# A change to a kernel

A Trainium2 kernel in raw Bass. Each change is traced through the code before it is run; then its result is given, and at the end why.

## The inputs

The reference program's inputs, by name, type and shape:

~~~text
L0_attn_x: float32 [4, 1024, 128]
L0_attn_Wq: float32 [128, 128]
L0_attn_bq: float32 [128]
L0_attn_Wk: float32 [128, 128]
L0_attn_bk: float32 [128]
L0_attn_Wv: float32 [128, 128]
L0_attn_bv: float32 [128]
L0_ffn_Wqkv: float32 [6, 128, 3072]
L0_ffn_q_scale: float32 [6, 64]
L0_ffn_k_scale: float32 [6, 64]
L0_ffn_Wo: float32 [6, 1024, 128]
L0_ffn_ln_g: float32 [6, 128]
L0_ffn_ln_b: float32 [6, 128]
L0_ffn_W1: float32 [6, 128, 682]
L0_ffn_b1: float32 [6, 682]
L0_ffn_W2: float32 [6, 341, 128]
L0_ffn_b2: float32 [6, 128]
L0_c: float32 [4, 128]
L0_wmod: float32 [128, 768]
~~~

## The kernel

This version passes the check below. Parts that the changes do not touch are left out, as marked.

~~~python
from contextlib import ExitStack
import concourse.bass as bass
from concourse import mybir
F32 = mybir.dt.float32
BF16 = mybir.dt.bfloat16
F32R = mybir.dt.float32r
ALU = mybir.AluOpType
ACT = mybir.ActivationFunctionType
AX = mybir.AxisListType
P = 128
B, S, D = 4, 1024, 128
DEPTH, HEADS, DH, WIN = 6, 16, 64, 32
INNER = HEADS * DH
DFF = int(D * 4 * 2 / 3)
QK_SCALE = 8.0
TOK = B * S
TILES = TOK // P
TPB = S // P
OCT = 8
PAIRS = OCT // 2
UPT = HEADS // OCT
UNITS = TILES * UPT
UNROLL = 4 * UPT
TPI = UNROLL // UPT
STEPS = DEPTH * UNITS
KEYS = 2 * WIN
PITCH = S + 1
HIST = 1
CH = 3
CW = [P, P, DFF - 2 * P]
BLK = 512
BLOCKS = TOK // BLK
NEG = -1.0e30
LNEPS = 1e-5
PARTS = ((0, 0), (0, 1), (1, 0))
RN_SCALE = 256.0
FFN_BANKS = (4, 6, 7)
SECTIONS = ((0, 0), (1, 0), (0, 1), (1, 1), (2, 0), (2, 1))
HALF = 2 * P
NORMS = ((0, 0), (1, 0), (0, 1), (2, 0), (1, 1), (3, 0), (2, 1), (3, 1))
NORM_AT = {bw: n for n, bw in enumerate(NORMS)}
def block_at(step, place):
    b = step // UNROLL - 2
    return b if step % UNROLL == place and 0 <= b < DEPTH * BLOCKS else None
def renewed_at(step, place):
    layer = (step - place) // UNITS
    return layer if (step - place) % UNITS == 0 and 0 < layer < DEPTH else None
def is_unit(n):
    return 0 <= n < STEPS
def build(nc, x, w_attn, b_qk, b_v, Wqkv, Wo, W1, W2, cols, b1_cols, gains, c_t, wmod, rot_tab, out):
    ctx = ExitStack()
    with ctx:
        def sb(name, shape, dt=F32):
            return ctx.enter_context(nc.sbuf_tensor(name, shape, dt))
        def sem(name):
            return ctx.enter_context(nc.semaphore(name))
        psum = ctx.enter_context(nc.psum_tensor("psum", [P, 8, 512], F32))
        bank = [psum[:, i, :] for i in range(8)]
# ... lines 59 to 77 left out
        sq = sb("sq", [P, 2 * OCT, DH])
        yT = sq[:, :, :].rearrange("p h d -> p (h d)").rearrange("p (h n) -> p h n", n=BLK)
        clamp_c = sb("clamp_c", [P, 2, B])
        rot_raw = sb("rot_raw", [P, TPB, 2, 2, DH])
        rot = sb("rot", [P, TPI, 2, 2, DH])
        qk_gain = sb("qk_gain", [P, DEPTH, 2, 2, DH])
        wqkv = sb("wqkv", [P, 3, INNER])
        whi = sb("whi", [P, 3, INNER], F32R)
        wlo = sb("wlo", [P, 3, INNER], F32R)
        wparts = (whi, wlo)
        wo = sb("wo", [P, INNER // P, D])
        wo_next = sb("wo_next", [P, INNER // P, D])
        w1 = sb("w1", [P, 2 * DFF])
        w2 = sb("w2", [P, CH, D])
        b1_col = sb("b1_col", [P, DEPTH, 2, CH])
# ... lines 93 to 100 left out
        xparts = (xhi, xlo)
# ... lines 102 to 104 left out
        ssg = sb("ssg", [P, 2 * OCT])
        lnss = sb("lnss", [P, 2 * OCT])
        rnorm = sb("rnorm", [P, 2 * OCT])
        qks = sb("qks", [P, 2 * OCT, DH])
        qkr = sb("qkr", [P, 2, 2 * OCT, DH])
        qbd = sb("qbd", [P, PAIRS, 4, 2, WIN])
        kT = sb("kT", [P, HEADS // 2, WIN + 2 * P])
        nmax = sb("nmax", [P, OCT])
        sdiff = sb("sdiff", [P, OCT, KEYS])
        prob = sb("prob", [P, 2, OCT, KEYS])
        psumr = sb("psumr", [P, 2, 2, OCT])
        probn = sb("probn", [P, OCT, KEYS])
        probT = sb("probT", [P, PAIRS, P])
        vtok = sb("vtok", [P, 2, UPT, OCT * DH])
        vsh = sb("vsh", [P, 2, UPT, OCT * DH])
        vwin = (vsh, vtok)
        aoT = sb("aoT", [P, 2, HEADS // 2, P])
        fst6 = sb("fst6", [P, TPI, 6])
        fmv = sb("fmv", [P, TPI, 2])
        fvar = sb("fvar", [P, TPI])
# ... lines 125 to 129 left out
        xn = sq[:, :, :].rearrange("p h d -> p (h d)").rearrange("p (t d) -> p t d", d=D)
        qkr_flat = qkr[:, :, :, :].rearrange("p s h d -> p (s h d)")
        yout = qkr_flat[:, 8 * D:16 * D].rearrange("p (h a d) -> p h a d", a=4, d=D)
        hT, qT, kgT = (x_mid[:, i * INNER:(i + 1) * INNER] for i in range(3))
        vg = vsh[:, 0, :, :].rearrange("p o n -> p (o n)").rearrange("p (t d) -> p t d", d=D)
        pg = work[:, :, :, :].rearrange("p h b d -> p h (b d)")
        pgT = yout[:, :, :, :].rearrange("p h a d -> p (h a) d")
        gmax = sb("gmax", [P, 2, 2])
        gsum = sb("gsum", [P, 2, 2])
        names = """xhi_ready projq_ready projk_ready x_first x_in small_in const_in gain_in ones_ready id_zero id_ready mask_ready pad_ready
            silu_step silu_ready wide_ready modp_ready mod_ready gap_ready clamp_step
            gst_step gmv_ready gve_step grstd_ready gxn_ready gtr_ready gh_ready gq_ready gqk_ready gv_ready gvt_step gvs_ready
            gs_ready gm_step gm_ready ge_ready gt_ready gte_a gte_d go_ready gri_step gx_ready gout_ready
            wqkv_in wo_in w1_in w2_in
            sqq_ready sqk_ready ssq_ready ssk_ready sg_ready ln_ready rn_ready rotq_ready rotk_ready add_ready qkr_ready trq_ready trk_ready seed_ready bits_set
            q_ready qk_ready sim_ready max_ready sub_ready p_ready pt_ready pts_ready vp_ready vs_ready pv_ready
            ri_ready aot_ready wo_ready x_mid_ready rot_made wo_moved pn_ready xs_ready w_hi w_lo sum_ready
            f_x f_t1 f_st f_mv f_ln f_rs f_no f_t2 f_xnT f_gate f_a f_gel f_u f_y f_out
            y_ready y_tr yo_ready y_sent""".split()
        s = {n: sem(n) for n in names}
        xsh_in = [sem(f"xsh_in{h}") for h in range(2)]
        vsh_in = [sem(f"vsh_in{k}") for k in range(2 * UPT)]
        block = ctx.enter_context(nc.Block())
        def need(eng, what, value):
            if value > 0:
                eng.wait_ge(s[what], value)
        @block.sync
        def _(sp):
            for b in range(B):
                sp.dma_start(xtok[:, b * TPB:(b + 1) * TPB, :],
                             x[b].rearrange("(t p) d -> p t d", p=P)).then_inc(s["x_in" if b else "x_first"], 16)
            sp.dma_start(wqkv[:, :, :].rearrange("p k n -> p (k n)"), Wqkv[0]).then_inc(s["wqkv_in"], 16)
            sp.dma_start(wo[:, :, :].rearrange("p k n -> p (k n)"), Wo[0]).then_inc(s["wo_in"], 16)
            sp.dma_start(w1[:, :], W1[0]).then_inc(s["w1_in"], 16)
            sp.dma_start(w2[:, :, :].rearrange("p k n -> p (k n)"), W2[0]).then_inc(s["w2_in"], 16)
            def x_half(n):
                if not is_unit(n) or n % 4:
                    return
                k = n // 4
                if n == 0:
                    sp.wait_ge(s["gout_ready"], 2)
                if n == UNROLL:
                    sp.wait_ge(s["gout_ready"], 2 * B)
                need(sp, "xs_ready", k)
                need(sp, "f_out", n // UNROLL - BLOCKS + 1)
                tile = n // UPT % TILES
                col = tile * P + tile // TPB + HIST
                sp.dma_start(xsh[0:64, k % 2, :], xs_in[0:64, col:col + HALF]).then_inc(xsh_in[k % 2], 16)
                sp.dma_start(xsh[64:P, k % 2, :], xs_in[64:P, col - 1:col - 1 + HALF]).then_inc(xsh_in[k % 2], 16)
            def values_shifted(n):
                if not is_unit(n):
                    return
                tp, oc = n // UPT % 2, n % UPT
                need(sp, "vs_ready", n + 1)
                need(sp, "pv_ready", n - 3)
                sp.dma_start(vsh[WIN:P, tp, oc, :], vtok[0:P - WIN, tp, oc, :]).then_inc(vsh_in[n % 4], 16)
                sp.dma_start(vsh[0:WIN, tp, oc, :], vtok[P - WIN:P, 1 - tp, oc, :]).then_inc(vsh_in[n % 4], 16)
            def ffn_fetched(b):
                if b is None:
                    return
                if b == 0:
                    sp.wait_ge(s["pad_ready"], 1)
                need(sp, "x_mid_ready", b * TPI + TPI)
                need(sp, "f_t2", b)
                col = b % BLOCKS * BLK + b % BLOCKS // 2 + 1
                sp.dma_start(ff_x[0:64], x_mid[0:64, col:col + BLK]).then_inc(s["f_x"], 16)
                sp.dma_start(ff_x[64:P], x_mid[64:P, col - 1:col - 1 + BLK]).then_inc(s["f_x"], 16)
            for step in range(STEPS + 2 * UNROLL):
                x_half(step)
                ffn_fetched(block_at(step, 1))
                values_shifted(step - 4)
            out_v = out.rearrange("b (k t p) d -> (b k) p t d", t=4, p=P)
            for i in range(BLOCKS // 2):
                for h in range(2):
                    sp.wait_ge(s["yo_ready"], i * 2 + h + 1)
                    sp.dma_start(out_v[i * 2 + h], yout[:, h, :, :]).then_inc(s["y_sent"], 16)
            sp.wait_ge(s["y_sent"], 16 * BLOCKS)
        @block.gpsimd
        def _(pool):
# ... lines 209 to 213 left out
            pool.tensor_copy(ident_bf[:, :], ident[:, :]).then_inc(s["id_ready"], 1)
            pool.memset(minus_half[:, :], -0.5).then_inc(s["ones_ready"], 1)
            pool.memset(xs_in[:, 0:B * PITCH:PITCH], 0.0)
            pool.memset(kT[:, :, 0:WIN], 0.0)
            pool.memset(qbd[:, :, :, :, :], 0.0)
            pool.memset(vtok[:, 1, :, :], 0.0)
            pool.memset(keep[:, 0:1], 0.0)
            pool.memset(keep[:, 1:2], 1.0)
            pool.memset(ssq[:, :, 1], 1e-24)
# ... lines 223 to 234 left out
            pool.wait_ge(s["ones_ready"], 1)
            def global_inverse(n):
                pool.wait_ge(s["gmv_ready"], n + 1)
                pool.tensor_tensor(vare[:, :], mv[:, :, 1], eps_row[:, :], ALU.add).then_inc(s["gve_step"], 1)
                pool.wait_ge(s["gve_step"], n + 1)
                pool.tensor_tensor(rstd[:, :], vare[:, :], minus_half[:, :], ALU.pow).then_inc(s["grstd_ready"], 1)
            def weights_low(layer, k):
                w, oc = SECTIONS[k]
                part = (slice(None), w, slice(oc * 512, oc * 512 + 512))
                pool.wait_ge(s["w_hi"], layer * len(SECTIONS) + k + 1)
                pool.tensor_tensor(wlo[part], wqkv[part], whi[part].bitcast(F32), ALU.subtract).then_inc(s["w_lo"], 1)
            global_inverse(0)
            for k in range(len(SECTIONS)):
                weights_low(0, k)
            for n in range(1, 2 * B):
                global_inverse(n)
            pool.wait_ge(s["go_ready"], B * TPB)
            pool.memset(x_mid[:, 0:B * PITCH:PITCH], 0.0).then_inc(s["pad_ready"], 1)
            def rotated(n):
                if not is_unit(n):
                    return
                need(pool, "rotq_ready", n + 1)
                need(pool, "rotk_ready", n + 1)
                need(pool, "qkr_ready", n)
                pool.tensor_tensor(qks[:, :, :], rcos, rsin, ALU.add).then_inc(s["add_ready"], 1)
            def normed(n):
                if not is_unit(n):
                    return
                need(pool, "add_ready", n + 1)
                need(pool, "rn_ready", n + 1)
                need(pool, "trk_ready", n - 1)
                pool.tensor_tensor(qkr[:, n % 2, :, :], qks[:, :, :], rnorm[:, :].unsqueeze(2).to_broadcast([P, 2 * OCT, DH]),
                                   ALU.mult).then_inc(s["qkr_ready"], 1)
            def probabilities(n):
                if not is_unit(n):
                    return
                need(pool, "ri_ready", n + 1)
                need(pool, "pt_ready", n)
                pool.tensor_tensor(probn[:, :, :], prob[:, n % 2, :, :], psumr[:, n % 2, 1, :].unsqueeze(2).to_broadcast([P, OCT, KEYS]),
                                   ALU.mult).then_inc(s["pn_ready"], 1)
            def x_low(n):
                if not is_unit(n) or n % 4:
                    return
                h = n // 4 % 2
                part = (slice(None), slice(2 * h, 2 * h + 2), slice(None))
                pool.wait_ge(s["xhi_ready"], n // 4 + 1)
                pool.tensor_tensor(xlo[part], xsh[:, h, :].rearrange("p (a n) -> p a n", n=P), xhi[part].bitcast(F32),
                                   ALU.subtract).then_inc(s["xs_ready"], 1)
            def rotary_gains(n):
                if not is_unit(n) or n % UPT:
                    return
                tile, layer = n // UPT, n // UNITS
                need(pool, "rotk_ready", n - 6)
                pool.tensor_tensor(rot[:, tile % TPI, :, :, :].rearrange("p k n d -> p (k n d)"),
                                   rot_raw[:, tile % TPB, :, :, :].rearrange("p k n d -> p (k n d)"),
                                   qk_gain[:, layer, :, :, :].rearrange("p k n d -> p (k n d)"), ALU.mult).then_inc(s["rot_made"], 1)
            def low_renewed(layer, *sections):
                if layer is None:
                    return
                for k in sections:
                    weights_low(layer, k)
            pool.wait_ge(s["gain_in"], 16 * 2)
            for step in range(STEPS + 2 * UNROLL):
                low_renewed(renewed_at(step, -1), 0, 1)
                low_renewed(renewed_at(step, 0), 2, 3)
                low_renewed(renewed_at(step, 2), 4)
                low_renewed(renewed_at(step, 3), 5)
                rotary_gains(step)
                x_low(step)
                probabilities(step - 5)
                rotated(step - 1)
                normed(step - 1)
        @block.scalar
        def _(act):
# ... lines 309 to 311 left out
            act.dma_start(wa[:, :, :], w_attn).then_inc(s["small_in"], 16)
            act.dma_start(bqk_col[:, :], b_qk).then_inc(s["small_in"], 16)
            act.dma_start(bv_row[:, :], b_v.to_broadcast([P, D])).then_inc(s["small_in"], 16)
            act.dma_start(rot_raw[:, :, :, :, :], rot_tab).then_inc(s["gain_in"], 16)
            act.dma_start(qk_gain[:, :, :, :, :].rearrange("p l a b d -> p (l a b d)"),
                          gains.to_broadcast([P, DEPTH * 4 * DH])).then_inc(s["gain_in"], 16)
            act.dma_start(vec_cols[:, :, :], cols).then_inc(s["const_in"], 16)
            act.dma_start(b1_col[:, :, :, :], b1_cols).then_inc(s["const_in"], 16)
# ... lines 320 to 324 left out
            def normed_first(b):
                for half in range(2):
                    act.wait_ge(s["gtr_ready"], NORM_AT[b, 0] * 2 + half + 1)
                    act.activation(hT[:, half * 512:half * 512 + 512], bank[half], ACT.Identity, scale=mod_col[:, 1, b:b + 1],
                                   bias=mod_col[:, 0, b:b + 1]).then_inc(s["gh_ready"], 1)
            def normed_second(b, half):
                act.wait_ge(s["gtr_ready"], NORM_AT[b, 1] * 2 + half + 1)
                col = b * PITCH + HIST + half * 512
                act.activation(xs_in[:, col:col + 512], bank[5 if b == B - 1 and half else 7], ACT.Identity,
                               scale=mod_col[:, 4, b:b + 1], bias=mod_col[:, 3, b:b + 1]).then_inc(s["gout_ready"], 1)
            def projected(b, n):
                dst = (qT, kgT)[n // 2]
                act.wait_ge(s["gq_ready"], b * 4 + n + 1)
                act.activation(dst[:, n % 2 * 512:n % 2 * 512 + 512], bank[2 + n], ACT.Identity,
                               bias=bqk_col[:, n // 2:n // 2 + 1]).then_inc(s["gqk_ready"], 1)
# ... lines 340 to 348 left out
            def turned_global(b, i):
                n = b * TPB + i
                act.wait_ge(s["gt_ready"], n + 1)
                act.wait_ge(s["go_ready"], n)
                act.activation(pgT[:, 0:4, :], bank[4].rearrange("p (a n) -> p a n", a=4), ACT.Copy).then_inc(s["gte_a"], 1)
            def weights_high(layer, k):
                w, oc = SECTIONS[k]
                part = (slice(None), w, slice(oc * 512, oc * 512 + 512))
                act.wait_ge(s["wqkv_in"], (layer + 1) * 16)
                need(act, ("projq_ready", "projk_ready", "vp_ready")[w], layer * UNITS - 1 + oc)
                act.activation(whi[part], wqkv[part], ACT.Copy).then_inc(s["w_hi"], 1)
            normed_first(0)
            for n in range(4):
                projected(0, n)
            for b in range(B):
# ... lines 364 to 366 left out
                for i in range(TPB):
# ... lines 368 to 372 left out
                        turned_global(b, i + 1)
                    if i in (2, 3) and b:
                        normed_second(b - 1, i - 2)
                    if i in (1, 2, 3) and b == 0:
                        weights_high(0, 2 * i - 2)
                        weights_high(0, 2 * i - 1)
                    if i == 7 and b + 1 < B:
                        for n in range(4):
                            projected(b + 1, n)
            for half in range(2):
                normed_second(B - 1, half)
            def attended(n):
                if not is_unit(n):
                    return
                tp, oc = n // UPT % 2, n % UPT
                need(act, "pv_ready", n + 1)
                need(act, "wo_ready", n // UPT - 1)
                act.activation(aoT[:, tp, oc * PAIRS:(oc + 1) * PAIRS, :].rearrange("p a (h n) -> p a h n", h=2),
                               psum[:, 6:8, 0:256].rearrange("p h (a n) -> p a h n", n=64), ACT.Copy).then_inc(s["aot_ready"], 1)
# ... lines 392 to 408 left out
            def square(n, w):
                if not is_unit(n):
                    return
                need(act, ("projq_ready", "projk_ready")[w], n + 1)
                need(act, ("ssq_ready", "ssk_ready")[w], n)
                act.activation(sq[:, w * OCT:(w + 1) * OCT, :], bank[w].rearrange("p (h n) -> p h n", n=DH),
                               ACT.Square).then_inc(s[("sqq_ready", "sqk_ready")[w]], 1)
# ... lines 416 to 423 left out
            def probabilities_turned(n):
                if not is_unit(n):
                    return
                need(act, "pt_ready", n + 1)
                need(act, "pv_ready", n)
                act.activation(probT[:, :, :], bank[4].rearrange("p (a n) -> p a n", a=PAIRS), ACT.Copy).then_inc(s["pts_ready"], 1)
            def values(n):
                if not is_unit(n):
                    return
                need(act, "vp_ready", n + 1)
                if n >= 2:
                    act.wait_ge(vsh_in[(n - 2) % 4], ((n - 2) // 4 + 1) * 32)
                act.activation(vtok[:, n // UPT % 2, n % UPT, :], bank[5], ACT.Copy).then_inc(s["vs_ready"], 1)
# ... lines 437 to 446 left out
            def mask_seeded(n):
                if not is_unit(n):
                    return
                if n == 0:
                    act.wait_ge(s["bits_set"], 1)
                need(act, "sub_ready", n)
                entry = 1 if n // UPT % TPB else 0
                act.activation(bank[3].rearrange("p (a k) -> p a k", a=PAIRS),
                               mask[:, entry:entry + 1, :, :].rearrange("p a b k -> p a (b k)").to_broadcast([P, PAIRS, 2 * KEYS]),
                               ACT.Copy).then_inc(s["seed_ready"], 1)
            def exponential(n):
                if not is_unit(n):
                    return
                need(act, "sub_ready", n + 1)
                need(act, "pn_ready", n - 1)
                act.activation(prob[:, n % 2, :, :], sdiff[:, :, :], ACT.Exp).then_inc(s["p_ready"], 1)
            def ffn_inverse(b):
                if b is None:
                    return
                act.wait_ge(s["f_mv"], b + 1)
                act.activation(fvar[:, :], fmv[:, :, 1], ACT.Ln, bias=eps_row[:, 0:1]).then_inc(s["f_ln"], 1)
                act.wait_ge(s["f_ln"], b + 1)
                need(act, "f_no", b)
                act.activation(frstd[:, :], fvar[:, :], ACT.Exp, scale=-0.5).then_inc(s["f_rs"], 1)
# ... lines 471 to 478 left out
            def ffn_gates(b):
                if b is None:
                    return
                act.preload_act_table(ACT.Gelu)
                for ch in range(CH):
                    w = CW[ch]
                    act.wait_ge(s["f_gate"], b * CH + ch + 1)
                    act.activation(gel[0:w, ch, :], bank[FFN_BANKS[ch]][0:w, :], ACT.Gelu,
                                   bias=b1_col[0:w, b // BLOCKS, 1, ch:ch + 1]).then_inc(s["f_gel"], 1)
                act.preload_act_table_set("natural_log_exp_and_others")
            def weights_fetched(layer):
                if layer is None:
                    return
                act.wait_ge(s["w_lo"], layer * len(SECTIONS))
                need(act, "wo_moved", layer - 1)
                act.dma_start(wqkv[:, :, :].rearrange("p k n -> p (k n)"), Wqkv[layer]).then_inc(s["wqkv_in"], 16)
                act.dma_start(wo_next[:, :, :].rearrange("p k n -> p (k n)"), Wo[layer]).then_inc(s["wo_in"], 16)
            def high_renewed(layer, *sections):
                if layer is None:
                    return
                for k in sections:
                    weights_high(layer, k)
            def output_renewed(layer):
                if layer is None:
                    return
                act.wait_ge(s["wo_in"], layer * 16 + 16)
                act.wait_ge(s["wo_ready"], layer * TILES)
                act.activation(wo[:, :, :], wo_next[:, :, :], ACT.Copy).then_inc(s["wo_moved"], 1)
            def ffn_renewed(layer):
                if layer is None:
                    return
                act.wait_ge(s["f_y"], layer * BLOCKS)
                act.dma_start(w1[:, :], W1[layer]).then_inc(s["w1_in"], 16)
                act.dma_start(w2[:, :, :].rearrange("p k n -> p (k n)"), W2[layer]).then_inc(s["w2_in"], 16)
            act.wait_ge(s["const_in"], 16 * 2)
            act.preload_act_table_set("natural_log_exp_and_others")
            for step in range(STEPS + 2 * UNROLL):
                weights_fetched(renewed_at(step, -8))
                output_renewed(renewed_at(step, 6))
                high_renewed(renewed_at(step, -1), 0, 1)
                high_renewed(renewed_at(step, 0), 2, 3)
                high_renewed(renewed_at(step, 2), 4)
                high_renewed(renewed_at(step, 3), 5)
                ffn_renewed(renewed_at(step, 15))
                mask_seeded(step - 3)
                ffn_inverse(block_at(step, 2))
# ... lines 525 to 537 left out
        def _(pe):
# ... lines 539 to 549 left out
            def norm_turn(b, which, half):
                n = NORM_AT[b, which]
                out = bank[half]
                if which:
                    out = bank[5 if b == B - 1 and half else 7]
                    if half == 0:
                        pe.wait_ge(s["gvt_step"], 2 * min(b + 2, B))
                        pe.wait_ge(s["gout_ready"], 2 * b)
                    elif b < B - 1:
                        pe.wait_ge(s["gout_ready"], 2 * b + 1)
                pe.wait_ge(s["gxn_ready"], n + 1)
                for i in range(4):
                    mm = pe.transpose(out[:, i * P:(i + 1) * P], xn[:, half * 4 + i, :], ident[:, :])
                mm.then_inc(s["gtr_ready"], 1)
            def project_global(b, k):
                pe.wait_ge(s["gh_ready"], b * 2 + 2)
                for n in (2 * k, 2 * k + 1):
                    pe.matmul(bank[2 + n], wa[:, k, :], hT[:, n % 2 * 512:n % 2 * 512 + 512], start=True, stop=True).then_inc(s["gq_ready"], 1)
# ... lines 568 to 627 left out
                norm_turn(B - 1, 1, half)
            def project(out, n, w):
                ti, oc = n // UPT % TPI, n % UPT
                if n % UNITS < UPT:
                    pe.wait_ge(s["w_lo"], n // UNITS * len(SECTIONS) + ((0, 1), (2, 3), (4, 5))[oc if w < 2 else 2][w if w < 2 else oc] + 1)
                for k, (xp, wp_) in enumerate(PARTS):
                    mm = pe.matmul(out, xparts[xp][:, ti, :], wparts[wp_][:, w, oc * 512:(oc + 1) * 512], start=(k == 0), stop=(k == 2))
                return mm
            def projection(n, w):
                if not is_unit(n):
                    return
                if n % 4 == 0:
                    pe.wait_ge(s["xs_ready"], n // 4 + 1)
                need(pe, ("rotq_ready", "rotk_ready")[w], n)
                project(bank[w], n, w).then_inc(s[("projq_ready", "projk_ready")[w]], 1)
            def scores(n):
                if not is_unit(n):
# ... lines 645 to 683 left out
            def value_projection(n):
                if not is_unit(n):
                    return
                need(pe, "vs_ready", n)
                if n % 2:
                    need(pe, "x_mid_ready", (n - 4 + 1) // UPT)
                project(bank[5], n, 2).then_inc(s["vp_ready"], 1)
# ... lines 691 to 708 left out
            def output(n):
# ... lines 710 to 713 left out
                need(pe, "vs_ready", min(n + 4, STEPS))
                need(pe, "x_mid_ready", tile)
                if tile % TILES == 0:
                    pe.wait_ge(s["wo_moved"] if tile else s["wo_in"], tile // TILES if tile else 16)
                for k in range(HEADS // 2):
                    mm = pe.matmul(bank[5][:, 0:P], wo[:, k, :], aoT[:, tp, k, :],
                                   start=(k == 0), stop=(k == HEADS // 2 - 1))
                mm.then_inc(s["wo_ready"], 1)
            def ffn_tokens(b):
                if b is None:
# ... lines 724 to 796 left out
        def _(dve):
# ... lines 798 to 861 left out
            def row_max(b, i):
                n = b * TPB + i
                dve.wait_ge(s["gs_ready"], n + 1)
                dve.tensor_reduce(gmax[:, i % 2, 0:1], psum[:, i % 2 * 2:i % 2 * 2 + 2, :], AX.XY, ALU.max, negate=True).then_inc(s["gm_step"], 1)
                dve.wait_ge(s["gm_step"], n + 1)
                dve.tensor_scalar(gmax[:, i % 2, 1:2], gmax[:, i % 2, 0:1], float(D) ** -0.5, None, ALU.mult).then_inc(s["gm_ready"], 1)
            def turned_global(b, i):
                n = b * TPB + i
                dve.wait_ge(s["gt_ready"], n + 1)
                dve.wait_ge(s["go_ready"], n)
                dve.tensor_copy(pgT[:, 4:8, :], bank[5].rearrange("p (a n) -> p a n", a=4)).then_inc(s["gte_d"], 1)
            def inverse_global(b, i):
                n = b * TPB + i
                dve.wait_ge(s["ge_ready"], n + 1)
                if n >= 2:
                    dve.wait_ge(s["gx_ready"], n - 1)
                dve.reciprocal(gsum[:, i % 2, 1:2], gsum[:, i % 2, 0:1]).then_inc(s["gri_step"], 1)
            def updated(b, i):
                n = b * TPB + i
                dve.wait_ge(s["gri_step"], n + 1)
                dve.wait_ge(s["go_ready"], n + 1)
                xt = xtok[:, n, :]
                dve.scalar_tensor_tensor(out=xt, in0=bank[6][:, 0:D], scalar=gsum[:, i % 2, 1:2], in1=xt,
                                         op0=ALU.mult, op1=ALU.add).then_inc(s["gx_ready"], 1)
# ... lines 886 to 915 left out
            def square_sum(n, w):
                if not is_unit(n):
                    return
                need(dve, ("sqq_ready", "sqk_ready")[w], n + 1)
                need(dve, "sg_ready", n)
                dve.tensor_reduce(ssq[:, w * OCT:(w + 1) * OCT, 0], sq[:, w * OCT:(w + 1) * OCT, :], AX.X,
                                  ALU.add).then_inc(s[("ssq_ready", "ssk_ready")[w]], 1)
            def guarded(n):
                if not is_unit(n):
                    return
                need(dve, "ssq_ready", n + 1)
                need(dve, "ssk_ready", n + 1)
                need(dve, "ln_ready", n)
                dve.tensor_reduce(ssg[:, :], ssq[:, :, :], AX.X, ALU.max).then_inc(s["sg_ready"], 1)
            def rotation(n, w):
                if not is_unit(n):
                    return
                H = DH // 2
                ti = n // UPT % TPI
                need(dve, "rot_made", n // UPT + 1)
                need(dve, ("sqq_ready", "sqk_ready")[w], n + 1)
                need(dve, "add_ready", n)
                x3 = bank[w].rearrange("p (h d) -> p h d", d=DH)
                def table(k, lo, size):
                    return rot[:, ti, k, w, lo:lo + size].unsqueeze(1).to_broadcast([P, OCT, size])
# ... lines 941 to 952 left out
            def probability_sum(n):
                if not is_unit(n):
                    return
                need(dve, "p_ready", n + 1)
                need(dve, "pn_ready", n - 1)
                dve.tensor_reduce(psumr[:, n % 2, 0, :], prob[:, n % 2, :, :], AX.X, ALU.add).then_inc(s["sum_ready"], 1)
            def inverse_sum(n):
                if not is_unit(n):
                    return
                need(dve, "sum_ready", n + 1)
                dve.reciprocal(psumr[:, n % 2, 1, :], psumr[:, n % 2, 0, :]).then_inc(s["ri_ready"], 1)
            def row_maximum(n):
                if not is_unit(n):
                    return
                need(dve, "sim_ready", n + 1)
                dve.tensor_reduce(nmax[:, :], bank[3].rearrange("p (a k) -> p a k", k=KEYS), AX.X, ALU.max,
                                  negate=True).then_inc(s["max_ready"], 1)
            def below_maximum(n):
                if not is_unit(n):
                    return
                need(dve, "max_ready", n + 1)
                need(dve, "p_ready", n)
                dve.tensor_tensor(sdiff[:, :, :], bank[3].rearrange("p (a k) -> p a k", k=KEYS),
                                  nmax[:, :].unsqueeze(2).to_broadcast([P, OCT, KEYS]), ALU.add).then_inc(s["sub_ready"], 1)
# ... lines 977 to 1047 left out
    half = np.arange(0, DH, 2, dtype=f)
# ... lines 1049 to 1060 left out
def kernel(**inputs):
# ... lines 1062 to 1073 left out
    data = {
        "x": a["x"],
        "w_attn": _np.stack([a["Wq"], a["Wk"], a["Wv"]], 1),
        "b_qk": _np.stack([a["bq"], a["bk"]], 1),
        "b_v": a["bv"].reshape(1, D),
        "Wqkv": a["Wqkv"],
        "Wo": a["Wo"].reshape(DEPTH, INNER // P, P, D).transpose(0, 2, 1, 3).reshape(DEPTH, P, INNER),
        "W1": a["W1"],
        "W2": w2.reshape(DEPTH, CH, P, D).transpose(0, 2, 1, 3).reshape(DEPTH, P, CH * D),
# ... lines 1083 to 1091 left out
    for name, v in data.items():
        v = _np.ascontiguousarray(v)
        arrays[name + "_dram"] = v
        args.append(nc.dram_tensor(name + "_dram", v.shape, _mybir.dt.from_np(v.dtype), kind="ExternalInput").ap())
    o = nc.dram_tensor("out_0_dram", (B, S, D), F32, kind="ExternalOutput").ap()
# ... lines 1097 to 1100 left out
~~~

## The check

Each version is built for the chip and then run in the instruction-level simulator with its race detector on. The run must end, and the outputs must be finite and agree with the reference within bounds. A version can fail by a data race, a semaphore race, a deadlock, NaN or inf, wrong values, a read of memory that it has not written, or a refusal by the build. The simulator fills memory that was never written with NaN and refuses most reads of bytes that still belong to an earlier tile.

## Change 1, to the kernel above

~~~diff
--- before.py
+++ after.py
@@ -36,6 +36,8 @@
 RN_SCALE = 256.0
 FFN_BANKS = (4, 6, 7)
 SECTIONS = ((0, 0), (1, 0), (0, 1), (1, 1), (2, 0), (2, 1))
+SECTION_AT = {wo: k for k, wo in enumerate(SECTIONS)}
+PIECES = len(SECTIONS) // 2
 HALF = 2 * P
 NORMS = ((0, 0), (1, 0), (0, 1), (2, 0), (1, 1), (3, 0), (2, 1), (3, 1))
 NORM_AT = {bw: n for n, bw in enumerate(NORMS)}
@@ -52,6 +54,9 @@
     with ctx:
         def sb(name, shape, dt=F32):
             return ctx.enter_context(nc.sbuf_tensor(name, shape, dt))
+        def shared(name, shape):
+            with nc.sbuf_tensor(name, shape, F32) as t:
+                return t
         def sem(name):
             return ctx.enter_context(nc.semaphore(name))
         psum = ctx.enter_context(nc.psum_tensor("psum", [P, 8, 512], F32))
@@ -78,15 +83,10 @@
         sq = sb("sq", [P, 2 * OCT, DH])
         yT = sq[:, :, :].rearrange("p h d -> p (h d)").rearrange("p (h n) -> p h n", n=BLK)
         clamp_c = sb("clamp_c", [P, 2, B])
-        rot_raw = sb("rot_raw", [P, TPB, 2, 2, DH])
-        rot = sb("rot", [P, TPI, 2, 2, DH])
-        qk_gain = sb("qk_gain", [P, DEPTH, 2, 2, DH])
-        wqkv = sb("wqkv", [P, 3, INNER])
-        whi = sb("whi", [P, 3, INNER], F32R)
-        wlo = sb("wlo", [P, 3, INNER], F32R)
-        wparts = (whi, wlo)
+        rot = sb("rot", [P, TPB, 2, 2, DH])
+        wfetch = shared("wfetch", [P, len(SECTIONS), 2, 512])
+        wparts = sb("wparts", [P, len(SECTIONS), 2, 512], F32R)
         wo = sb("wo", [P, INNER // P, D])
-        wo_next = sb("wo_next", [P, INNER // P, D])
         w1 = sb("w1", [P, 2 * DFF])
         w2 = sb("w2", [P, CH, D])
         b1_col = sb("b1_col", [P, DEPTH, 2, CH])
@@ -105,20 +105,12 @@
         ssg = sb("ssg", [P, 2 * OCT])
         lnss = sb("lnss", [P, 2 * OCT])
         rnorm = sb("rnorm", [P, 2 * OCT])
-        qks = sb("qks", [P, 2 * OCT, DH])
         qkr = sb("qkr", [P, 2, 2 * OCT, DH])
-        qbd = sb("qbd", [P, PAIRS, 4, 2, WIN])
-        kT = sb("kT", [P, HEADS // 2, WIN + 2 * P])
         nmax = sb("nmax", [P, OCT])
         sdiff = sb("sdiff", [P, OCT, KEYS])
-        prob = sb("prob", [P, 2, OCT, KEYS])
         psumr = sb("psumr", [P, 2, 2, OCT])
         probn = sb("probn", [P, OCT, KEYS])
-        probT = sb("probT", [P, PAIRS, P])
-        vtok = sb("vtok", [P, 2, UPT, OCT * DH])
         vsh = sb("vsh", [P, 2, UPT, OCT * DH])
-        vwin = (vsh, vtok)
-        aoT = sb("aoT", [P, 2, HEADS // 2, P])
         fst6 = sb("fst6", [P, TPI, 6])
         fmv = sb("fmv", [P, TPI, 2])
         fvar = sb("fvar", [P, TPI])
@@ -130,6 +122,22 @@
         xn = sq[:, :, :].rearrange("p h d -> p (h d)").rearrange("p (t d) -> p t d", d=D)
         qkr_flat = qkr[:, :, :, :].rearrange("p s h d -> p (s h d)")
         yout = qkr_flat[:, 8 * D:16 * D].rearrange("p (h a d) -> p h a d", a=4, d=D)
+        with ExitStack() as early:
+            rot_raw = early.enter_context(nc.sbuf_tensor("rot_raw", [P, TPB, 2 * 2 * DH], F32))
+            qk_gain = early.enter_context(nc.sbuf_tensor("qk_gain", [P, DEPTH, 2 * 2 * DH], F32))
+            wraw = early.enter_context(nc.sbuf_tensor("wraw", [P, 2, 2, 512], F32))
+            rstage = shared("rstage", [P, 2, TPB, 2 * 2 * DH])
+            wstage = early.enter_context(nc.sbuf_tensor("wstage", [P, 2, 2, 2, 512], F32R))
+        vtok = sb("vtok", [P, 2, UPT, OCT * DH])
+        vwin = (vsh, vtok)
+        kT = sb("kT", [P, HEADS // 2, WIN + 2 * P])
+        qbd = sb("qbd", [P, PAIRS, 4, 2, WIN])
+        aoT = sb("aoT", [P, 2, HEADS // 2, P])
+        qks = sb("qks", [P, 2 * OCT, DH])
+        prob = sb("prob", [P, 2, OCT, KEYS])
+        probT = sb("probT", [P, PAIRS, P])
+        wsplit = nc.dram_tensor("wsplit", (DEPTH - 1, len(SECTIONS), P, 2 * 512), F32, kind="Internal").ap()
+        rsplit = nc.dram_tensor("rsplit", (DEPTH - 1, P, TPB * 2 * 2 * DH), F32, kind="Internal").ap()
         hT, qT, kgT = (x_mid[:, i * INNER:(i + 1) * INNER] for i in range(3))
         vg = vsh[:, 0, :, :].rearrange("p o n -> p (o n)").rearrange("p (t d) -> p t d", d=D)
         pg = work[:, :, :, :].rearrange("p h b d -> p h (b d)")
@@ -140,15 +148,20 @@
             silu_step silu_ready wide_ready modp_ready mod_ready gap_ready clamp_step
             gst_step gmv_ready gve_step grstd_ready gxn_ready gtr_ready gh_ready gq_ready gqk_ready gv_ready gvt_step gvs_ready
             gs_ready gm_step gm_ready ge_ready gt_ready gte_a gte_d go_ready gri_step gx_ready gout_ready
-            wqkv_in wo_in w1_in w2_in
+            overlays_set wo_in w1_in w2_in
             sqq_ready sqk_ready ssq_ready ssk_ready sg_ready ln_ready rn_ready rotq_ready rotk_ready add_ready qkr_ready trq_ready trk_ready seed_ready bits_set
             q_ready qk_ready sim_ready max_ready sub_ready p_ready pt_ready pts_ready vp_ready vs_ready pv_ready
-            ri_ready aot_ready wo_ready x_mid_ready rot_made wo_moved pn_ready xs_ready w_hi w_lo sum_ready
+            ri_ready aot_ready wo_ready x_mid_ready rot_made pn_ready xs_ready w_hi w_lo sum_ready
             f_x f_t1 f_st f_mv f_ln f_rs f_no f_t2 f_xnT f_gate f_a f_gel f_u f_y f_out
             y_ready y_tr yo_ready y_sent""".split()
         s = {n: sem(n) for n in names}
         xsh_in = [sem(f"xsh_in{h}") for h in range(2)]
         vsh_in = [sem(f"vsh_in{k}") for k in range(2 * UPT)]
+        wraw_in = [sem(f"wraw_in{k}") for k in range(2)]
+        w_stored = [sem(f"w_stored{k}") for k in range(2)]
+        r_stored = [sem(f"r_stored{k}") for k in range(2)]
+        wparts_in = [sem(f"wparts_in{k}") for k in range(len(SECTIONS))]
+        rot_in = [sem(f"rot_in{k}") for k in range(2)]
         block = ctx.enter_context(nc.Block())
         def need(eng, what, value):
             if value > 0:
@@ -158,10 +171,50 @@
             for b in range(B):
                 sp.dma_start(xtok[:, b * TPB:(b + 1) * TPB, :],
                              x[b].rearrange("(t p) d -> p t d", p=P)).then_inc(s["x_in" if b else "x_first"], 16)
-            sp.dma_start(wqkv[:, :, :].rearrange("p k n -> p (k n)"), Wqkv[0]).then_inc(s["wqkv_in"], 16)
+            def raw_fetched(j):
+                layer, k = j // PIECES, j % PIECES
+                sp.dma_start(wraw[:, j % 2, :, :].rearrange("p s n -> p (s n)"), Wqkv[layer][:, k * 1024:(k + 1) * 1024]).then_inc(wraw_in[j % 2], 16)
+            def split_stored(j):
+                layer, k = j // PIECES, j % PIECES
+                sp.dma_start(wsplit[layer - 1, 2 * k:2 * k + 2].rearrange("s p n -> p s n"),
+                             wstage[:, j % 2, :, :, :].bitcast(F32).rearrange("p s h n -> p s (h n)")).then_inc(w_stored[j % 2], 16)
+            raw_fetched(0)
+            raw_fetched(1)
             sp.dma_start(wo[:, :, :].rearrange("p k n -> p (k n)"), Wo[0]).then_inc(s["wo_in"], 16)
             sp.dma_start(w1[:, :], W1[0]).then_inc(s["w1_in"], 16)
             sp.dma_start(w2[:, :, :].rearrange("p k n -> p (k n)"), W2[0]).then_inc(s["w2_in"], 16)
+            for layer in range(1, DEPTH):
+                sp.wait_ge(s["rot_made"], layer + 1)
+                sp.dma_start(rsplit[layer - 1], rstage[:, layer % 2, :, :].rearrange("p t n -> p (t n)")).then_inc(r_stored[layer % 2], 16)
+            for j in range(DEPTH * PIECES):
+                sp.wait_ge(s["w_lo"], j + 1)
+                if j + 2 < DEPTH * PIECES:
+                    raw_fetched(j + 2)
+                if j >= PIECES:
+                    split_stored(j)
+            def section_renewed(layer, k):
+                if layer is None:
+                    return
+                w, oc = SECTIONS[k]
+                if layer == 1 and k == 0:
+                    for half in range(2):
+                        sp.wait_ge(w_stored[half], 16 * ((DEPTH * PIECES - PIECES + half) // 2))
+                sp.wait_ge(s[("projq_ready", "projk_ready", "vp_ready")[w]], layer * UNITS - 1 + oc)
+                sp.dma_start(wfetch[:, k, :, :].rearrange("p h n -> p (h n)"), wsplit[layer - 1, k]).then_inc(wparts_in[k], 16)
+            def rotation_renewed(layer, half):
+                if layer is None:
+                    return
+                if layer == 1 and half == 0:
+                    sp.wait_ge(r_stored[1], 16 * 3)
+                    sp.wait_ge(r_stored[0], 16 * 2)
+                sp.wait_ge(s["rotk_ready"], layer * UNITS - (1 - half) * UNROLL)
+                sp.dma_start(rot[:, half * TPI:(half + 1) * TPI, :, :, :].rearrange("p t k n d -> p (t k n d)"),
+                             rsplit[layer - 1][:, half * TPI * 4 * DH:(half + 1) * TPI * 4 * DH]).then_inc(rot_in[half], 16)
+            def output_renewed(layer):
+                if layer is None:
+                    return
+                sp.wait_ge(s["wo_ready"], layer * TILES)
+                sp.dma_start(wo[:, :, :].rearrange("p k n -> p (k n)"), Wo[layer]).then_inc(s["wo_in"], 16)
             def x_half(n):
                 if not is_unit(n) or n % 4:
                     return
@@ -198,6 +251,15 @@
                 x_half(step)
                 ffn_fetched(block_at(step, 1))
                 values_shifted(step - 4)
+                rotation_renewed(renewed_at(step, -6), 0)
+                section_renewed(renewed_at(step, -2), SECTION_AT[0, 0])
+                section_renewed(renewed_at(step, -2), SECTION_AT[1, 0])
+                section_renewed(renewed_at(step, -1), SECTION_AT[0, 1])
+                section_renewed(renewed_at(step, -1), SECTION_AT[1, 1])
+                section_renewed(renewed_at(step, 1), SECTION_AT[2, 0])
+                section_renewed(renewed_at(step, 2), SECTION_AT[2, 1])
+                rotation_renewed(renewed_at(step, 2), 1)
+                output_renewed(renewed_at(step, 6))
             out_v = out.rearrange("b (k t p) d -> (b k) p t d", t=4, p=P)
             for i in range(BLOCKS // 2):
                 for h in range(2):
@@ -214,9 +276,6 @@
             pool.tensor_copy(ident_bf[:, :], ident[:, :]).then_inc(s["id_ready"], 1)
             pool.memset(minus_half[:, :], -0.5).then_inc(s["ones_ready"], 1)
             pool.memset(xs_in[:, 0:B * PITCH:PITCH], 0.0)
-            pool.memset(kT[:, :, 0:WIN], 0.0)
-            pool.memset(qbd[:, :, :, :, :], 0.0)
-            pool.memset(vtok[:, 1, :, :], 0.0)
             pool.memset(keep[:, 0:1], 0.0)
             pool.memset(keep[:, 1:2], 1.0)
             pool.memset(ssq[:, :, 1], 1e-24)
@@ -238,15 +297,38 @@
                 pool.tensor_tensor(vare[:, :], mv[:, :, 1], eps_row[:, :], ALU.add).then_inc(s["gve_step"], 1)
                 pool.wait_ge(s["gve_step"], n + 1)
                 pool.tensor_tensor(rstd[:, :], vare[:, :], minus_half[:, :], ALU.pow).then_inc(s["grstd_ready"], 1)
-            def weights_low(layer, k):
-                w, oc = SECTIONS[k]
-                part = (slice(None), w, slice(oc * 512, oc * 512 + 512))
-                pool.wait_ge(s["w_hi"], layer * len(SECTIONS) + k + 1)
-                pool.tensor_tensor(wlo[part], wqkv[part], whi[part].bitcast(F32), ALU.subtract).then_inc(s["w_lo"], 1)
+            def rotary_gains(layer):
+                if layer >= 3:
+                    pool.wait_ge(r_stored[layer % 2], 16 * ((layer - 1) // 2))
+                dst = rstage[:, layer % 2, :, :] if layer else rot[:, :, :, :, :].rearrange("p t k n d -> p t (k n d)")
+                pool.tensor_tensor(dst, rot_raw[:, :, :], qk_gain[:, layer:layer + 1, :].to_broadcast([P, TPB, 4 * DH]),
+                                   ALU.mult).then_inc(s["rot_made"], 1)
+            def weights_split(j):
+                layer, k, slot = j // PIECES, j % PIECES, j % 2
+                pool.wait_ge(wraw_in[slot], 16 * (j // 2 + 1))
+                if j in (PIECES, PIECES + 1):
+                    pool.wait_ge(r_stored[1], 16 * 3)
+                    pool.wait_ge(r_stored[0], 16 * 2)
+                elif layer:
+                    pool.wait_ge(w_stored[slot], 16 * ((j - PIECES) // 2))
+                parts = wstage[:, slot, :, :, :] if layer else wparts[:, 2 * k:2 * k + 2, :, :]
+                pool.tensor_copy(parts[:, :, 0, :], wraw[:, slot, :, :]).then_inc(s["w_hi"], 1)
+                pool.wait_ge(s["w_hi"], j + 1)
+                pool.tensor_tensor(parts[:, :, 1, :], wraw[:, slot, :, :], parts[:, :, 0, :].bitcast(F32), ALU.subtract).then_inc(s["w_lo"], 1)
             global_inverse(0)
-            for k in range(len(SECTIONS)):
-                weights_low(0, k)
-            for n in range(1, 2 * B):
+            pool.wait_ge(s["gain_in"], 16 * 2)
+            for layer in range(DEPTH):
+                rotary_gains(layer)
+            for j in range(DEPTH * PIECES):
+                if j and j % PIECES == 0:
+                    global_inverse(j // PIECES)
+                weights_split(j)
+            for half in range(2):
+                pool.wait_ge(w_stored[half], 16 * ((DEPTH * PIECES - PIECES + half) // 2))
+            pool.memset(kT[:, :, 0:WIN], 0.0)
+            pool.memset(qbd[:, :, :, :, :], 0.0)
+            pool.memset(vtok[:, 1, :, :], 0.0).then_inc(s["overlays_set"], 1)
+            for n in range(DEPTH, 2 * B):
                 global_inverse(n)
             pool.wait_ge(s["go_ready"], B * TPB)
             pool.memset(x_mid[:, 0:B * PITCH:PITCH], 0.0).then_inc(s["pad_ready"], 1)
@@ -280,26 +362,7 @@
                 pool.wait_ge(s["xhi_ready"], n // 4 + 1)
                 pool.tensor_tensor(xlo[part], xsh[:, h, :].rearrange("p (a n) -> p a n", n=P), xhi[part].bitcast(F32),
                                    ALU.subtract).then_inc(s["xs_ready"], 1)
-            def rotary_gains(n):
-                if not is_unit(n) or n % UPT:
-                    return
-                tile, layer = n // UPT, n // UNITS
-                need(pool, "rotk_ready", n - 6)
-                pool.tensor_tensor(rot[:, tile % TPI, :, :, :].rearrange("p k n d -> p (k n d)"),
-                                   rot_raw[:, tile % TPB, :, :, :].rearrange("p k n d -> p (k n d)"),
-                                   qk_gain[:, layer, :, :, :].rearrange("p k n d -> p (k n d)"), ALU.mult).then_inc(s["rot_made"], 1)
-            def low_renewed(layer, *sections):
-                if layer is None:
-                    return
-                for k in sections:
-                    weights_low(layer, k)
-            pool.wait_ge(s["gain_in"], 16 * 2)
             for step in range(STEPS + 2 * UNROLL):
-                low_renewed(renewed_at(step, -1), 0, 1)
-                low_renewed(renewed_at(step, 0), 2, 3)
-                low_renewed(renewed_at(step, 2), 4)
-                low_renewed(renewed_at(step, 3), 5)
-                rotary_gains(step)
                 x_low(step)
                 probabilities(step - 5)
                 rotated(step - 1)
@@ -312,8 +375,8 @@
             act.dma_start(wa[:, :, :], w_attn).then_inc(s["small_in"], 16)
             act.dma_start(bqk_col[:, :], b_qk).then_inc(s["small_in"], 16)
             act.dma_start(bv_row[:, :], b_v.to_broadcast([P, D])).then_inc(s["small_in"], 16)
-            act.dma_start(rot_raw[:, :, :, :, :], rot_tab).then_inc(s["gain_in"], 16)
-            act.dma_start(qk_gain[:, :, :, :, :].rearrange("p l a b d -> p (l a b d)"),
+            act.dma_start(rot_raw[:, :, :].rearrange("p t n -> p (t n)"), rot_tab.rearrange("p t k n d -> p (t k n d)")).then_inc(s["gain_in"], 16)
+            act.dma_start(qk_gain[:, :, :].rearrange("p l n -> p (l n)"),
                           gains.to_broadcast([P, DEPTH * 4 * DH])).then_inc(s["gain_in"], 16)
             act.dma_start(vec_cols[:, :, :], cols).then_inc(s["const_in"], 16)
             act.dma_start(b1_col[:, :, :, :], b1_cols).then_inc(s["const_in"], 16)
@@ -351,12 +414,6 @@
                 act.wait_ge(s["gt_ready"], n + 1)
                 act.wait_ge(s["go_ready"], n)
                 act.activation(pgT[:, 0:4, :], bank[4].rearrange("p (a n) -> p a n", a=4), ACT.Copy).then_inc(s["gte_a"], 1)
-            def weights_high(layer, k):
-                w, oc = SECTIONS[k]
-                part = (slice(None), w, slice(oc * 512, oc * 512 + 512))
-                act.wait_ge(s["wqkv_in"], (layer + 1) * 16)
-                need(act, ("projq_ready", "projk_ready", "vp_ready")[w], layer * UNITS - 1 + oc)
-                act.activation(whi[part], wqkv[part], ACT.Copy).then_inc(s["w_hi"], 1)
             normed_first(0)
             for n in range(4):
                 projected(0, n)
@@ -373,9 +430,6 @@
                         turned_global(b, i + 1)
                     if i in (2, 3) and b:
                         normed_second(b - 1, i - 2)
-                    if i in (1, 2, 3) and b == 0:
-                        weights_high(0, 2 * i - 2)
-                        weights_high(0, 2 * i - 1)
                     if i == 7 and b + 1 < B:
                         for n in range(4):
                             projected(b + 1, n)
@@ -486,24 +540,6 @@
                     act.activation(gel[0:w, ch, :], bank[FFN_BANKS[ch]][0:w, :], ACT.Gelu,
                                    bias=b1_col[0:w, b // BLOCKS, 1, ch:ch + 1]).then_inc(s["f_gel"], 1)
                 act.preload_act_table_set("natural_log_exp_and_others")
-            def weights_fetched(layer):
-                if layer is None:
-                    return
-                act.wait_ge(s["w_lo"], layer * len(SECTIONS))
-                need(act, "wo_moved", layer - 1)
-                act.dma_start(wqkv[:, :, :].rearrange("p k n -> p (k n)"), Wqkv[layer]).then_inc(s["wqkv_in"], 16)
-                act.dma_start(wo_next[:, :, :].rearrange("p k n -> p (k n)"), Wo[layer]).then_inc(s["wo_in"], 16)
-            def high_renewed(layer, *sections):
-                if layer is None:
-                    return
-                for k in sections:
-                    weights_high(layer, k)
-            def output_renewed(layer):
-                if layer is None:
-                    return
-                act.wait_ge(s["wo_in"], layer * 16 + 16)
-                act.wait_ge(s["wo_ready"], layer * TILES)
-                act.activation(wo[:, :, :], wo_next[:, :, :], ACT.Copy).then_inc(s["wo_moved"], 1)
             def ffn_renewed(layer):
                 if layer is None:
                     return
@@ -513,12 +549,6 @@
             act.wait_ge(s["const_in"], 16 * 2)
             act.preload_act_table_set("natural_log_exp_and_others")
             for step in range(STEPS + 2 * UNROLL):
-                weights_fetched(renewed_at(step, -8))
-                output_renewed(renewed_at(step, 6))
-                high_renewed(renewed_at(step, -1), 0, 1)
-                high_renewed(renewed_at(step, 0), 2, 3)
-                high_renewed(renewed_at(step, 2), 4)
-                high_renewed(renewed_at(step, 3), 5)
                 ffn_renewed(renewed_at(step, 15))
                 mask_seeded(step - 3)
                 ffn_inverse(block_at(step, 2))
@@ -628,14 +658,16 @@
                 norm_turn(B - 1, 1, half)
             def project(out, n, w):
                 ti, oc = n // UPT % TPI, n % UPT
-                if n % UNITS < UPT:
-                    pe.wait_ge(s["w_lo"], n // UNITS * len(SECTIONS) + ((0, 1), (2, 3), (4, 5))[oc if w < 2 else 2][w if w < 2 else oc] + 1)
+                if n % UNITS < UPT and n >= UNITS:
+                    pe.wait_ge(wparts_in[SECTION_AT[w, oc]], n // UNITS * 16)
                 for k, (xp, wp_) in enumerate(PARTS):
-                    mm = pe.matmul(out, xparts[xp][:, ti, :], wparts[wp_][:, w, oc * 512:(oc + 1) * 512], start=(k == 0), stop=(k == 2))
+                    mm = pe.matmul(out, xparts[xp][:, ti, :], wparts[:, SECTION_AT[w, oc], wp_, :], start=(k == 0), stop=(k == 2))
                 return mm
             def projection(n, w):
                 if not is_unit(n):
                     return
+                if n == 0 and w == 0:
+                    pe.wait_ge(s["overlays_set"], 1)
                 if n % 4 == 0:
                     pe.wait_ge(s["xs_ready"], n // 4 + 1)
                 need(pe, ("rotq_ready", "rotk_ready")[w], n)
@@ -714,7 +746,7 @@
                 need(pe, "vs_ready", min(n + 4, STEPS))
                 need(pe, "x_mid_ready", tile)
                 if tile % TILES == 0:
-                    pe.wait_ge(s["wo_moved"] if tile else s["wo_in"], tile // TILES if tile else 16)
+                    pe.wait_ge(s["wo_in"], tile // TILES * 16 + 16)
                 for k in range(HEADS // 2):
                     mm = pe.matmul(bank[5][:, 0:P], wo[:, k, :], aoT[:, tp, k, :],
                                    start=(k == 0), stop=(k == HEADS // 2 - 1))
@@ -931,8 +963,11 @@
                 if not is_unit(n):
                     return
                 H = DH // 2
-                ti = n // UPT % TPI
-                need(dve, "rot_made", n // UPT + 1)
+                ti, layer = n // UPT % TPB, n // UNITS
+                if w == 0 and n == 0:
+                    dve.wait_ge(s["rot_made"], 1)
+                if w == 0 and layer and n % UNITS in (0, UNROLL):
+                    dve.wait_ge(rot_in[ti // TPI], layer * 16)
                 need(dve, ("sqq_ready", "sqk_ready")[w], n + 1)
                 need(dve, "add_ready", n)
                 x3 = bank[w].rearrange("p (h d) -> p h d", d=DH)
@@ -1076,7 +1111,7 @@
         "w_attn": _np.stack([a["Wq"], a["Wk"], a["Wv"]], 1),
         "b_qk": _np.stack([a["bq"], a["bk"]], 1),
         "b_v": a["bv"].reshape(1, D),
-        "Wqkv": a["Wqkv"],
+        "Wqkv": _np.stack([a["Wqkv"].reshape(DEPTH, D, 3, UPT, 512)[:, :, w, oc] for w, oc in SECTIONS], 2).reshape(DEPTH, D, 3 * INNER),
         "Wo": a["Wo"].reshape(DEPTH, INNER // P, P, D).transpose(0, 2, 1, 3).reshape(DEPTH, P, INNER),
         "W1": a["W1"],
         "W2": w2.reshape(DEPTH, CH, P, D).transpose(0, 2, 1, 3).reshape(DEPTH, P, CH * D),
~~~

### Trace

**1. Hunks.**
- Constants: `SECTION_AT`, `PIECES` = 3.
- `shared` returns a tensor whose `with` has already exited.
- `rot` grows to TPB tiles; `wfetch` (shared) precedes `wparts` (F32R); `wqkv`, `whi`, `wlo`, `wo_next` go.
- Seven loop buffers are allocated after the `early` block (`rot_raw`, `qk_gain`, `wraw`, `rstage` shared, `wstage`); DRAM `wsplit`, `rsplit` are new.
- Semaphores: `overlays_set`, `wraw_in`, `w_stored`, `r_stored`, `wparts_in`, `rot_in` come; `wqkv_in`, `wo_moved` go.
- SP: `raw_fetched`, `split_stored`, `rsplit` stores, three renewals and their places.
- Pool: three memsets move; `rotary_gains(layer)`, `weights_split`, new places for the `global_inverse` calls; loop calls go.
- ACT: flattened loads; all weight functions except `ffn_renewed` go.
- PE: `project`, `projection`, `output` waits.
- DVE: `rotation` index and waits.
- Host: `Wqkv` in SECTIONS order.

**2. Aliases, per partition.** `wfetch` and `wparts` are 24576 bytes each. Inside `early`: `rot_raw` 8192, `qk_gain` 6144, `wraw` 8192, then `rstage` 16384 freed and `wstage` 16384; total 38912. The seven later buffers are `vtok` 8192, `kT` 9216, `qbd` 4096, `aoT` 8192, `qks` 4096, `prob` 4096, `probT` 2048; total 39936.

Space: 53248 bytes leave (`rot_raw`, `qk_gain`, `wqkv`, `wo_next`, `whi`, `wlo`: 8192+6144+12288+4096+24576 = 55296, corrected). `rot` adds 4096 and `wparts` 24576. The footprint shrinks.

**3. Who writes `wparts` for layers 1 to 5?** `section_renewed` writes under the name `wfetch`; `project` reads `wparts`. No printed line copies between them. The result is right only if the allocator gives `wparts` the bytes just freed by `wfetch`. The allocator is not printed. Layer 0 is written under `wparts` itself by `weights_split(0..2)`. Ordering holds on the bytes: `pe.wait_ge(wparts_in[...], n // UNITS * 16)` has one semaphore per section. The passing code already views shared bytes, but through one tensor's name; this is a second name, and the Trainium skill does not say how the simulator's ownership check treats it. The point stays open.

**4. DMA legality.** The Trainium skill, "DMA: Bandwidth & Descriptors", states that a cast needs the GpSimd queue, that a float32r source reads as float32 and that a float32r destination always casts. `section_renewed` has the F32 `wfetch` as destination; `split_stored` has a `.bitcast(F32)` source. Both are plain copies on SP. Descriptor runs are 4096 bytes.

**5. New Pool operands.** All are SBUF. The F32R subtract output existed on Pool. `pool.tensor_copy(parts[:, :, 0, :], wraw...)` with an F32R output is new, moved from ACT. The low part is `wraw` minus the stored high part, so the sum is consistent with whatever rounding the copy applies. The Trainium skill does not say whether Pool's copy into float32r is refused. The subtract follows `pool.wait_ge(s["w_hi"], j + 1)`, and `w_hi` now has one incrementer.

**6. Rotary staging.** After `gain_in` 32, layer 0 writes `rot`; layers 1, 3, 5 use slot 1 and layers 2, 4 slot 0. Layer 3 waits `r_stored[1]` 16, layer 4 `r_stored[0]` 16, layer 5 `r_stored[1]` 32. SP stores layer L after `rot_made` L+1. The store of layer 3 needs `rot_made` 4, which follows Pool's wait for 16, so one DMA per semaphore is in flight. Totals are 48 and 32, the values waited later.

**7. Weight split, j = 0..17.** `raw_fetched(j + 2)` follows `w_lo` j+1, the last read of that slot, and Pool waits `16 * (j // 2 + 1)`.
- j=3 (slot 1) and j=4 (slot 0) first write `wstage` after `r_stored` 48/32, so `rstage` has been read out.
- j=5: `w_stored[1]` 16, the store of j=3. j=6: `w_stored[0]` 16. j=17: `w_stored[1]` 112, stores 3..15, seven of them.
- Final waits: half 0 gives 15//2 = 7 stores (4..16), 112; half 1 gives 8 stores (3..17), 128. Both match.

Piece k holds host columns k·1024.., sections 2k and 2k+1, stored as `wsplit[layer-1, 2k:2k+2]` in (h n) order; `PARTS` index h through `wp_`. Layout agrees.

**8. Deadlock in the prologue?** `global_inverse` runs 0, then 1..5 before j = 3, 6, 9, 12, 15, then 6, 7: the order is unchanged. Apart from its own `w_hi`, `weights_split` itself waits only on SP's transfers, and SP's prologue waits only on Pool. No printed global-phase line waits on the split. `global_stats`, `values_global` and their neighbours are partly left out. SP reaches `x_half(0)` only after `w_lo` 18, which needs `gmv_ready` 6; `gout_ready` comes from ACT and needs nothing further from SP.

**9. Overlays.** The memsets follow both final `w_stored` waits. Store 17 followed `w_lo` 18; `r_stored` 48 followed `rot_made` 6. So the last reads of `wraw`, `wstage`, `rot_raw`, `qk_gain` are complete. Only the `vtok` memset increments `overlays_set`. Are the `kT` and `qbd` memsets covered? The Trainium skill, "GPSIMD Engine Reference", describes a per-instruction completion over eight cores, each serving its own partitions and moving on after finishing its share; each core therefore finishes the earlier memsets first. Whether the race detector credits this is not printed; the writers `q_turned`, `k_turned` are left out, but sit behind `qkr_ready`, later Pool increments. Every loop write to the overlays descends from `projection(0, 0)`, which waits `overlays_set` 1. That wait also covers layer 0 of `wparts`, replacing the removed `w_lo` wait, since Pool waited `w_stored` after `w_lo` 18.

**10. Renewals at layer 1 (UNITS 64, UNROLL 8).**
- Section (0,0): `projq_ready` 63 means unit 62, the last oc=0 reader, is done; (0,1) waits 64. Values use `vp_ready` alike. First reads of `wsplit` follow `w_stored` 112/128 at SP step 62.
- `rot` half 0 (tiles 0–3): last readers are units 48..55; the wait is `rotk_ready` 56. Half 1: `rotk_ready` 64. DVE waits `rot_in[0]` at unit 64 (ti 0) and `rot_in[1]` at unit 72 (ti 4). Q-rotation reads are covered through `add_ready` up to the second-last unit; the last one precedes its K-rotation on DVE's queue.
- `wo`: `wo_ready` 32 follows the last matmul of tile 31; matmuls complete in program order. PE waits `wo_in` 32 at tile 32. Layer 5 gives 96.

**11. Do SP's new waits block its own later DMAs?** `x_half(64)` comes at step 64, after waits for `projq/projk_ready` 64, which need no `x_half` later than `x_half(60)`. Step 65 and 66 need `vp_ready` 63, 64: these need `vs_ready` 63, hence `values_shifted(60)` from step 64, and `x_mid_ready` 30, whose tile uses units up to 59, shifted by step 63. Step 70 needs `wo_ready` 32: `vs_ready` about 67 needs `values_shifted(64)` from step 68 and `vp_ready` 67, which needs `wparts_in` from steps 65, 66 and `x_half(64)`. All are issued earlier. The PE loop order is left out.

**12. Weighing.** Every printed count matches and no cycle appears. The riskiest access is PE reading `wparts` bytes written as `wfetch`, ordered by the `wparts_in` wait but resting on the unseen allocator and ownership check (G or F); next is Pool's F32R copy (H), then the single increment over three memsets (B). None is shown by printed lines. The forecast is a pass.

Verdict before the run: it passes the check (chance of passing: 66 in 100).

### Result

The version read memory that it had not written, or went out of bounds.

~~~text
RuntimeError: Attempt to read data for sbuf tensor wparts (id: 23) accessed memory that's potentially conflicting with
  - wfetch (line 58, 
~~~

## Trying a fix

Step 3 named this fault: the refused read is of `wparts`, over bytes that the renewal DMA wrote as `wfetch`; the message is cut at line 58. The renewal must write `wparts` itself; step 4's cast rule puts that F32-to-F32R DMA on the GpSimd queue.

~~~diff
--- before.py
+++ after.py
@@ -85,5 +85,4 @@
         clamp_c = sb("clamp_c", [P, 2, B])
         rot = sb("rot", [P, TPB, 2, 2, DH])
-        wfetch = shared("wfetch", [P, len(SECTIONS), 2, 512])
         wparts = sb("wparts", [P, len(SECTIONS), 2, 512], F32R)
         wo = sb("wo", [P, INNER // P, D])
@@ -193,13 +192,4 @@
                 if j >= PIECES:
                     split_stored(j)
-            def section_renewed(layer, k):
-                if layer is None:
-                    return
-                w, oc = SECTIONS[k]
-                if layer == 1 and k == 0:
-                    for half in range(2):
-                        sp.wait_ge(w_stored[half], 16 * ((DEPTH * PIECES - PIECES + half) // 2))
-                sp.wait_ge(s[("projq_ready", "projk_ready", "vp_ready")[w]], layer * UNITS - 1 + oc)
-                sp.dma_start(wfetch[:, k, :, :].rearrange("p h n -> p (h n)"), wsplit[layer - 1, k]).then_inc(wparts_in[k], 16)
             def rotation_renewed(layer, half):
                 if layer is None:
@@ -253,10 +243,4 @@
                 values_shifted(step - 4)
                 rotation_renewed(renewed_at(step, -6), 0)
-                section_renewed(renewed_at(step, -2), SECTION_AT[0, 0])
-                section_renewed(renewed_at(step, -2), SECTION_AT[1, 0])
-                section_renewed(renewed_at(step, -1), SECTION_AT[0, 1])
-                section_renewed(renewed_at(step, -1), SECTION_AT[1, 1])
-                section_renewed(renewed_at(step, 1), SECTION_AT[2, 0])
-                section_renewed(renewed_at(step, 2), SECTION_AT[2, 1])
                 rotation_renewed(renewed_at(step, 2), 1)
                 output_renewed(renewed_at(step, 6))
@@ -363,5 +347,16 @@
                 pool.tensor_tensor(xlo[part], xsh[:, h, :].rearrange("p (a n) -> p a n", n=P), xhi[part].bitcast(F32),
                                    ALU.subtract).then_inc(s["xs_ready"], 1)
+            def sections_renewed(layer, *sections):
+                if layer is None:
+                    return
+                for k in sections:
+                    w, oc = SECTIONS[k]
+                    pool.wait_ge(s[("projq_ready", "projk_ready", "vp_ready")[w]], layer * UNITS - 1 + oc)
+                    pool.dma_start(wparts[:, k, :, :].rearrange("p h n -> p (h n)"), wsplit[layer - 1, k]).then_inc(wparts_in[k], 16)
             for step in range(STEPS + 2 * UNROLL):
+                sections_renewed(renewed_at(step, -1), 0, 1)
+                sections_renewed(renewed_at(step, 0), 2, 3)
+                sections_renewed(renewed_at(step, 2), 4)
+                sections_renewed(renewed_at(step, 3), 5)
                 x_low(step)
                 probabilities(step - 5)
~~~

Writes and reads now share the name `wparts`. Pool already waits for `w_stored` 112 and 128 before its loop, so `wsplit` is complete, and the renewals stand at the steps where the passing kernel's `low_renewed` stood, behind the same projection counts. Space does not grow. The new risks are the casting DMA into float32r, which should leave already rounded values alone, and a second fault among the overlaid buffers. A pass is likelier than not. Chance of passing: 66 in 100.

The patched version passed the check.

The run confirms that renewals written as `wparts` are accepted, and that Pool issues them without deadlock or race; the patched version was not run on a chip. This is a cure: writer and reader share one tensor, so no address match is assumed. It gives up SP's issue of these transfers, and Pool's queue now waits for the projection counts. All six sections stand one step later in Pool's loop than they stood in SP's.

## Why change 1 failed

The check's description and the message decide the case: most reads of bytes that still belong to an earlier tile are refused, and the message names a read of `wparts` that conflicts with `wfetch`. Before the change, `whi` and `wlo` were written and read under their own names. The code orders the renewal before the read through `wparts_in`, so likely only the checker objects to the alias, provided both tensors start at the same address (not run on a chip).

The trace in hindsight. Step 3 found the pair, "writes under the name `wfetch`; `project` reads `wparts`", and then stopped at "The point stays open", although the check's own description states the rule.

Running both branches would have closed the point without seeing the allocator. If the tensors alias, PE reads bytes last written as `wfetch`, which the check refuses. If they do not, `wparts` keeps layer 0's weights for layers 1 to 5, and the values are wrong. Neither branch passes.

Step 12's "None is shown by printed lines" is therefore false. It named the ownership check as unseen and still forecast a pass.

Step 2's first figure of 53248 is wrong; the step itself corrects it to 55296. The two lesser suspicions, Pool's F32R copy and the single `overlays_set` increment, both remain in the patched version, and the build and the simulator accepted them. Neither was run on a chip.

To carry over. When a change overlays tensors by freeing one and allocating another, check for each read that the last write to those bytes was made through the same tensor or a view of it. Most reads of bytes last written through another tensor fail this check even when a semaphore orders them; write the tensor that the reader names, by a transfer that is legal for its dtype.
